# A change to a kernel

A Trainium2 kernel in raw Bass. Each change is traced through the code before it is run; then its result is given, and at the end why.

## The inputs

The reference program's inputs, by name, type and shape:

~~~text
L0_attn_x: float32 [32, 512, 256]
L0_attn_Wq: float32 [256, 256]
L0_attn_bq: float32 [256]
L0_attn_Wk: float32 [256, 256]
L0_attn_bk: float32 [256]
L0_attn_Wv: float32 [256, 256]
L0_attn_bv: float32 [256]
L0_attn_Wp: float32 [256, 256]
L0_attn_bp: float32 [256]
L0_attn_Wo: float32 [256, 256]
L0_attn_bo: float32 [256]
L0_attn_u: float32 [1, 16, 1, 16]
L0_attn_v: float32 [1, 16, 1, 16]
L0_ffn_gate_w: float32 [256, 8]
L0_ffn_w1: float32 [8, 256, 1024]
L0_ffn_w2: float32 [8, 1024, 256]
~~~

## The kernel

This version passes the check below. Parts that the changes do not touch are left out, as marked.

~~~python
from contextlib import ExitStack
import numpy as np
import concourse.bass as bass
from concourse import mybir
ALU = mybir.AluOpType
ACT = mybir.ActivationFunctionType
F32 = mybir.dt.float32
F32R = mybir.dt.float32r
BF16 = mybir.dt.bfloat16
U32 = mybir.dt.uint32
AX_X = mybir.AxisListType.X
P = 128
D = 256
DC = D // P
B = 32
S = 512
TT = S // P
H = 16
HD = D // H
NQ = 4
QH = H // NQ
GH = 2
ROWS = P // GH
COPIES = ROWS // HD
MH = P // HD
NE = 8
F = 1024
FC = F // P
CAP = 2 * S // NE
HALF = B // 2
GB = 4
NG = B // GB
EPS = 1e-5
NEG = -3.0e38
SPLITS = ((0, 0), (0, 1), (1, 0))
def wait(eng, sem, value):
    if isinstance(value, int) and value <= 0:
        return
    eng.wait_ge(sem, value)
def wait_alone(eng, sem, value):
    wait(eng, sem, value)
    if not isinstance(value, int):
        eng.nop(nofuse=True)
def first_apart(eng, n, body):
    body(0)
    with eng.Fori(1, n) as i:
        body(i)
def ends_apart(eng, n, body):
    body(0)
    with eng.Fori(1, n - 1) as i:
        body(i)
    body(n - 1)
class Memory:
    def __init__(self, nc, ctx, phase):
        self.nc, self.ctx, self.phase = nc, ctx, phase
    def sb(self, name, shape, dt=F32):
        return self.ctx.enter_context(self.nc.sbuf_tensor(f"{self.phase}_{name}", shape, dt))
    def ps(self, name, shape):
        return self.ctx.enter_context(self.nc.psum_tensor(f"{self.phase}_{name}", shape, F32))
    def sem(self, name):
        return self.ctx.enter_context(self.nc.semaphore(f"{self.phase}_{name}"))
def shape_constants():
    pos = np.arange(S, dtype=np.float32)
    idx = np.arange(D // 2, dtype=np.float32)
    inv = (np.float32(1.0) / np.float32(10000.0) ** (np.float32(2.0) * idx / np.float32(D))).astype(np.float32)
    ang = (pos[:, None] * inv[None, :]).astype(np.float32)
    sinusoid = np.ascontiguousarray(np.concatenate([np.sin(ang), np.cos(ang)], axis=-1).astype(np.float32).T)
    ident = np.eye(P, dtype=np.float32)
    first_row = (np.arange(2)[None, :] * HALF + np.arange(P)[:, None] // NE).astype(np.float32) * np.float32(S)
    picks_high = ((1, 1, 0, 0), (1, 0, 1, 0))
    spread = np.zeros((P, 2, 2, P), np.float32)
    for head in range(MH):
        for kind in range(2):
            for copy in range(COPIES):
                row = head % GH * ROWS + copy * HD
                spread[head * HD:(head + 1) * HD, kind, 1 - picks_high[kind][copy], row:row + HD] = np.eye(HD)
    return sinusoid, ident, first_row, spread
def attention_phase(nc, x, gate_w, w, consts, xn_d, xt_d, xs_d, att_d, sums_d, picks, chosen):
    sin_d, ident_d, first_row_d, spread_d = consts
    NS = 4
    PACK = P // 4
    EARLY = 3
    LEAD = 5
    LAG = 2
    NX = 8
    NW = 4
    BH = 2 * H
    QUADS = 2 * NQ
    GROUPS = BH // GH
    NG8 = H // GH
    TILES = BH // MH
    QUERIES, KEYS = 0, 1
    ITERS = B // 2
    with ExitStack() as ctx:
        m = Memory(nc, ctx, "att")
        ident = m.sb("ident", [P, P])
# ... lines 97 to 129 left out
        top, den, inv = (small[:, k * P:(k + 1) * P] for k in range(3))
# ... lines 131 to 172 left out
        const_in = m.sem("const_in")
        biased = m.sem("biased")
# ... lines 175 to 218 left out
        def even_group(kk, last):
            g = kk // GH + 1
            return g if kk % GH == 0 and not (last and g >= GROUPS) else None
        def odd_group(kk, last):
            g = (kk + 7) // GH
            return g if kk % GH == 1 and not (last and g >= GROUPS) else None
        def query_tile(kk, last):
            t = (kk + 3) // MH + 1
            return t if kk % MH == 5 and not (last and t >= TILES) else None
# ... lines 228 to 236 left out
        def lists_at(i, kk):
            return isinstance(i, int) and i == EARLY - 1 and kk == H + 1
        def of_slot(kk):
            return kk % NX, kk // NX
# ... lines 241 to 243 left out
        with nc.Block() as block:
            @block.sync
            def _(sp):
                def load_x(b):
                    sp.dma_start(xin[:, b % NS], x[b].rearrange("(p t) d -> p t d", t=TT)).then_inc(x_in[b % NS], 16)
# ... lines 249 to 313 left out
                def body(i):
                    first = isinstance(i, int) and i == 0
                    last = isinstance(i, int) and i == ITERS - 1
                    for kk in range(BH):
                        if not (last and kk + LEAD - 1 >= BH):
                            write_x(i, kk + LEAD - 1)
                        if not (last and kk + LEAD - 2 >= BH):
                            read_x(i, kk + LEAD - 2)
                        if kk % H == 4 and not last:
                            load_xt(i * 2 + 2 + kk // H)
                        if kk % QH == 0 and not (first and kk < 2 * QH):
                            store_o(i, kk // QH - 2)
# ... lines 326 to 336 left out
                def in_order(tile):
                    return tile.rearrange("p (q t) -> p t q", t=TT)
                def by_tile(tile):
                    return tile.rearrange("p (t q) -> p t q", t=TT)
# ... lines 341 to 377 left out
                def body(i):
                    last = isinstance(i, int) and i == ITERS - 1
                    for t in range(1, TILES + 1):
                        if not (last and t >= TILES):
                            keys(i, t)
                            with_u(i, t)
                        if t % 2 and not last:
                            split_xt(i * 2 + 2 + t // 2, t // 2)
                        if not (last and t + 1 >= TILES):
                            with_v(i, t + 1)
# ... lines 388 to 469 left out
                def body(i):
                    first = isinstance(i, int) and i == 0
                    last = isinstance(i, int) and i == ITERS - 1
                    for kk in range(BH):
                        positions = not (last and kk + LEAD >= BH)
                        queries = query_tile(kk - 1, last) if kk else None
                        keys = key_tile(kk - 1, last) if kk else None
                        if not (first and kk == 0):
                            exponential(i, kk - 1, 1)
                            exponential(i, kk - 1, 2)
                        if queries is not None:
                            keep_queries(i, queries)
                        if keys is not None:
                            keep_keys(i, keys)
                        if positions:
                            x_evacuate(i, kk + LEAD, 0)
                        if not (first and kk == 0):
                            exponential(i, kk - 1, 3)
                            exponential(i, kk, 0)
                        if positions:
                            x_evacuate(i, kk + LEAD, 1)
                        if not (first and kk < LAG):
                            t_evacuate(i, kk - LAG)
                        if kk % QH == 2 and not (first and kk < QH):
                            o_evacuate(i, kk // QH - 1)
# ... lines 495 to 630 left out
                def body(i):
                    first = isinstance(i, int) and i == 0
                    last = isinstance(i, int) and i == ITERS - 1
                    for kk in range(BH):
                        even, odd = even_group(kk, last), odd_group(kk, last)
                        values = values_at(kk, last)
                        turning = not (first and kk < LAG)
                        add(i, kk, 1)
                        add(i, kk, 2)
                        if turning:
                            t_evacuate(i, kk - LAG, 0)
                            t_evacuate(i, kk - LAG, 1)
                        if even is not None:
                            kd_evacuate(i, even)
                        if odd is not None:
                            qv_evacuate(i, odd)
                        add(i, kk, 3)
                        if not (last and kk == BH - 1):
                            add(i, kk + 1, 0)
                        if turning:
                            t_evacuate(i, kk - LAG, 2)
                        if even is not None:
                            qu_evacuate(i, even)
                        if values:
                            stage_v(i, *values)
                        if lists_at(i, kk):
                            keep_lists()
                        for n in picks_at(i, kk):
                            if n < 6 * (CAP // 8):
                                pick(n)
                            elif n == 6 * (CAP // 8):
                                list_tokens()
# ... lines 663 to 671 left out
            def _(pe):
# ... lines 673 to 712 left out
                def project_k(i, t):
                    project(1, t, k_full)
# ... lines 715 to 776 left out
                def turn(i, kk, c):
                    n = i * BH + kk
                    pe.wait_ge(exp_done, (n + 1) * TT)
                    if c == 1:
                        wait(pe, t_out_act, n)
                    else:
                        wait(pe, t_out_dve, n * (TT - 1) + max(c - 1, 0))
                    for t in range(TT):
                        ins = pe.transpose(tp[:, c % 2, t * P:(t + 1) * P], shifted[:, kk % NX, t, c * P:(c + 1) * P], ident[:, :])
                    ins.then_inc(t_full, 1)
                def times_values(i, kk):
                    n = i * BH + kk
                    pe.wait_ge(v_ready, (i * 2 + kk // H + 1) * 2)
                    if kk % QH == 0:
                        wait(pe, o_out, i * QUADS + kk // QH)
                    for c in range(TT):
                        if c < TT - 1:
                            pe.wait_ge(t_out_dve, n * (TT - 1) + c + 1)
                        else:
                            pe.wait_ge(t_out_act, n + 1)
                        for t in range(TT):
                            ins = pe.matmul(op[32 * t:32 * t + HD + 1, kk % QH * P:(kk % QH + 1) * P], val[:, kk // H % 2, c, kk % H, :],
                                            pt[:, c, t * P:(t + 1) * P], start=(c == 0), stop=(c == TT - 1))
                    ins.then_inc(o_full, 1)
                pe.wait_ge(gate_in, 32)
                for b in range(B):
# ... lines 803 to 805 left out
                    if b == 2:
                        pe.wait_ge(const_in, 16 * CONST_LOADS)
                    if b in (2, 3):
                        project_positions(b - 2)
# ... lines 810 to 867 left out
                def body(i):
                    first = isinstance(i, int) and i == 0
                    last = isinstance(i, int) and i == ITERS - 1
                    for kk in range(BH):
                        even, odd = even_group(kk, last), odd_group(kk, last)
                        values = values_at(kk, last)
                        turning = not (first and kk < LAG)
                        scores(i, kk, 0, last)
                        if not (first and kk < LAG + 1):
                            times_values(i, kk - LAG - 1)
                        if turning:
                            turn(i, kk - LAG, 0)
                            turn(i, kk - LAG, 1)
                        if even is not None:
                            if not (first and kk == 0):
                                odd_done(i, kk - 1, last)
                            if kk and odd_group(kk - 1, last) is None:
                                pe.wait_ge(qu_out, i * GROUPS + even)
                            spread_kd(i, even)
                        if odd is not None:
                            pe.wait_ge(qu_out, i * GROUPS + even_group(kk - 1, last) + 1)
                            spread_qv(i, odd)
                        scores(i, kk, 1, last)
                        if turning:
                            turn(i, kk - LAG, 2)
                            turn(i, kk - LAG, 3)
                        if even is not None:
                            pe.wait_ge(kd_out, i * GROUPS + even + 1)
                            spread_qu(i, even)
                        if odd is not None:
                            pe.wait_ge(qv_out, i * GROUPS + odd + 1)
                        if query_tile(kk, last) is not None:
                            project_q(i, query_tile(kk, last))
                        if key_tile(kk, last) is not None:
                            project_k(i, key_tile(kk, last))
                        if values:
                            project_v(i, *values)
                        if lists_at(i, kk):
                            pe.wait_ge(listed, 4)
                            for h in range(2):
                                pe.transpose(mp[:, h * P:(h + 1) * P], token[:, h], ident[:, :])
                                ins = pe.transpose(mp[:, (2 + h) * P:(3 + h) * P], best[:, h], ident[:, :])
                            ins.then_inc(back, 1)
# ... lines 911 to 918 left out
                        turn(ITERS, k - LAG, t)
                    times_values(ITERS, k - LAG)
CONST_LOADS = 3 + 4 + 5 + 1
def ffn_phase(nc, w1, w2, ident_d, xn_d, picks_t, probs_t, ffn_d, sums_d, inv_d):
    with ExitStack() as ctx:
        m = Memory(nc, ctx, "ffn")
        ident = m.sb("ident", [P, P])
        picks = picks_t[:, :].rearrange("p (b e) -> p b e", e=NE)
# ... lines 927 to 935 left out
        hp = m.sb("hp", [P, 2, 2, FC, S], F32R)
        ys = m.sb("ys", [P, 2, GB, D])
        sums = m.sb("sums", [P, B * H * S // P])
        up = m.ps("up", [P, 4, S])
        yp = m.ps("yp", [P, 2, S])
        tx = m.ps("tx", [P, DC, GB * CAP])
        ident_in = m.sem("ident_in")
# ... lines 943 to 956 left out
        x_low = m.sem("x_low")
# ... lines 958 to 961 left out
        y_full = m.sem("y_full")
        y_out = m.sem("y_out")
        y_stored = [m.sem(f"y_stored{s}") for s in range(2)]
        with nc.Block() as block:
            @block.sync
            def _(sp):
                def load_w(e):
                    wait_alone(sp, w1_low, e)
                    sp.dma_start(w1s[:, :, :], w1[bass.ds(e, 1)].rearrange("o (c p) f -> p (o c) f", p=P)).then_inc(w1_in, 16)
                    wait_alone(sp, w2_low, e)
                    sp.dma_start(w2s[:, :, :], w2[bass.ds(e, 1)].rearrange("o (c p) d -> p (o c) d", p=P)).then_inc(w2_in, 16)
                sp.dma_start(ident[:, :], ident_d).then_inc(ident_in, 16)
                load_w(0)
                sp.wait_ge(cleared, 1)
                for g in range(NG):
                    rows = ffn_d[g * GB * S:(g + 1) * GB * S].rearrange("(p k r) d -> p k (r d)", p=P, r=TT)
                    sp.dma_start(rows, zero[:, :].unsqueeze(1).to_broadcast([P, GB * S // P // TT, TT * D])).then_inc(zeroed[g], 16)
                flat = "b (g h) t -> (b g) (h t)"
                sp.dma_start(sums[:, :], sums_d.rearrange(flat, g=P // B)).then_inc(sums_in, 16)
                sp.wait_ge(inverted, 1)
                sp.dma_start(inv_d.rearrange(flat, g=P // B), sums[:, :]).then_inc(inv_stored, 16)
                load_w(1)
                with sp.Fori(2, NE) as e:
                    load_w(e)
                sp.wait_ge(inv_stored, 16)
            @block.gpsimd
            def _(pool):
                def gather(t):
                    e, g = t // NG, t % NG
                    wait_alone(pool, x_turned, t - 1)
                    for k in range(GB):
                        pool.indirect_dma_start(xg[:, g % 2, k], None, xn_d,
                                                bass.IndirectOffsetOnAxis(ap=picks[:, g * GB + k, e:e + 1], axis=0)
                                                ).then_inc(x_in[g % 2], 16)
                def scatter(t):
                    e, g = t // NG, t % NG
                    if e == 0:
                        wait_alone(pool, zeroed[g], 16)
                    for k in range(GB):
                        wait_alone(pool, y_out, t * GB + k + 1)
                        pool.indirect_dma_start(ffn_d, bass.IndirectOffsetOnAxis(ap=picks[:, g * GB + k, e:e + 1], axis=0),
                                                ys[:, g % 2, k], None, compute_op=ALU.add).then_inc(y_stored[g % 2], 16)
                gather(0)
                gather(1)
                pool.memset(zero[:, :], 0.0).then_inc(cleared, 1)
                for t in range(NE * NG):
                    if t + 2 < NE * NG:
                        gather(t + 2)
                    if t:
                        scatter(t - 1)
                scatter(NE * NG - 1)
                for s in range(2):
                    wait_alone(pool, y_stored[s], NE * NG // 2 * GB * 16)
            @block.scalar
            def _(act):
                def split_w(stage, parts, arrived, done, used, e, when):
                    act.wait_ge(arrived, (e + 1) * 16)
                    wait(act, used, when)
                    act.activation(parts[:, 0], stage[:, :, :], ACT.Copy).then_inc(done, 1)
                def split_x(e, g):
                    t = e * NG + g
                    act.wait_ge(x_turned, t + 1)
                    wait(act, up_full, (t - 1) * FC)
                    act.activation(xp[:, g % 2, 0], tx[:, :, :], ACT.Copy).then_inc(x_high, 1)
                def body(e):
                    last = isinstance(e, int) and e == NE - 1
                    split_w(w1s, w1p, w1_in, w1_high, up_full, e, e * (NG * FC))
                    for g in range(NG):
                        t = e * NG + g
                        for f in range(FC):
                            act.wait_ge(up_full, t * FC + f + 1)
                            if f == 0:
                                wait(act, y_full, (t - 1) * GB)
                            act.activation(hp[:, g % 2, 0, f], up[:, f % 4], ACT.Gelu_apprx_tanh).then_inc(h_high, 1)
                            wait(act, h_low, t * FC + f - 1)
                            act.activation(hf[:, f % 2], up[:, f % 4], ACT.Gelu_apprx_tanh).then_inc(h_full, 1)
                            if f == 2 and not (last and g == NG - 1):
                                split_x(e, g + 1)
                        if g == 0:
                            split_w(w2s, w2p, w2_in, w2_high, y_full, e, e * (NG * GB))
                split_x(0, 0)
                ends_apart(act, NE, body)
            @block.vector
            def _(dve):
                def split_x(e, g):
                    t = e * NG + g
                    dve.wait_ge(x_high, t + 1)
                    dve.tensor_tensor(xp[:, g % 2, 1], tx[:, :, :], xp[:, g % 2, 0].bitcast(F32), ALU.subtract).then_inc(x_low, 1)
                def y_evacuate(e, g, k):
                    t = e * NG + g
                    dve.wait_ge(y_full, t * GB + k + 1)
                    if k == 0:
                        wait(dve, y_stored[g % 2], (e * (NG // 2) + g // 2) * (GB * 16))
                    prob = probs[:, g % NG * GB + k, bass.ds(e + g // NG, 1)]
                    dve.tensor_scalar(ys[:, g % 2, k], yp[:, k % 2, 0:D], prob, None, ALU.mult).then_inc(y_out, 1)
                def body(e):
                    first = isinstance(e, int) and e == 0
                    last = isinstance(e, int) and e == NE - 1
                    dve.wait_ge(w1_high, e + 1)
                    dve.tensor_tensor(w1p[:, 1], w1s[:, :, :], w1p[:, 0].bitcast(F32), ALU.subtract).then_inc(w1_low, 1)
                    for g in range(NG):
                        t = e * NG + g
                        for f in range(FC):
                            dve.wait_ge(h_full, t * FC + f + 1)
                            dve.tensor_tensor(hp[:, g % 2, 1, f], hf[:, f % 2], hp[:, g % 2, 0, f].bitcast(F32),
                                              ALU.subtract).then_inc(h_low, 1)
                            if f == 2 and not (last and g == NG - 1):
                                split_x(e, g + 1)
                            if f % 2 and not (first and g == 0):
                                y_evacuate(e, g - 1, f // 2)
                        if g == 0:
                            dve.wait_ge(w2_high, e + 1)
                            dve.tensor_tensor(w2p[:, 1], w2s[:, :, :], w2p[:, 0].bitcast(F32), ALU.subtract).then_inc(w2_low, 1)
                        if g == 1 and first:
                            dve.wait_ge(sums_in, 16)
                            dve.reciprocal(sums[:, :], sums[:, :]).then_inc(inverted, 1)
                split_x(0, 0)
                ends_apart(dve, NE, body)
                for k in range(GB):
                    y_evacuate(NE, -1, k)
            @block.tensor
            def _(pe):
                def down(e, g, k, half):
                    t = e * NG + g
                    if half == 0:
                        if k == 0:
                            pe.wait_ge(h_low, (t + 1) * FC)
                            pe.wait_ge(w2_low, e + (1 if g >= 0 else 0))
                        wait(pe, y_out, t * GB + k - 1)
                    for f in range(4 * half, 4 * half + 4):
                        for s, (hi, wi) in enumerate(SPLITS):
                            ins = pe.matmul(yp[:, k % 2, 0:D], hp[:, g % 2, hi, f, k * CAP:(k + 1) * CAP], w2p[:, wi, f, :],
                                            start=(f == 0 and s == 0), stop=(f == FC - 1 and s == 2))
                    if half == 1:
                        ins.then_inc(y_full, 1)
                def turn(e, g):
                    t = e * NG + g
                    pe.wait_ge(x_in[g % 2], (e * (NG // 2) + g // 2 + 1) * (GB * 16))
                    wait(pe, x_low, t)
                    for c in range(DC):
                        for k in range(GB):
                            ins = pe.transpose(tx[:, c, k * CAP:(k + 1) * CAP], xg[:, g % 2, k, c * P:(c + 1) * P], ident[:, :])
                    ins.then_inc(x_turned, 1)
                def body(e):
                    first = isinstance(e, int) and e == 0
                    last = isinstance(e, int) and e == NE - 1
                    pe.wait_ge(w1_low, e + 1)
                    for g in range(NG):
                        t = e * NG + g
                        pe.wait_ge(x_low, t + 1)
                        for f in range(FC):
                            wait(pe, h_full, t * FC + f - 3)
                            for s, (wi, xi) in enumerate(SPLITS):
                                for c in range(DC):
                                    ins = pe.matmul(up[:, f % 4, :], w1p[:, wi, c, f * P:(f + 1) * P], xp[:, g % 2, xi, c, :],
                                                    start=(s == 0 and c == 0), stop=(s == 2 and c == DC - 1))
                            ins.then_inc(up_full, 1)
                            if f == 1 and not (last and g == NG - 1):
                                turn(e, g + 1)
                            if not (first and g == 0):
                                down(e, g - 1, f // 2, f % 2)
                pe.wait_ge(ident_in, 16)
                turn(0, 0)
                ends_apart(pe, NE, body)
                for k in range(GB):
                    down(NE, -1, k, 0)
                    down(NE, -1, k, 1)
def combine_phase(nc, x, Wo, bo, ffn_d, att_d, inv_d, out):
    NB = 4
    with ExitStack() as ctx:
        m = Memory(nc, ctx, "out")
        wo = m.sb("wo", [P, DC, D])
        bob = m.sb("bob", [P, D])
        att = m.sb("att", [P, NB, DC, S])
        inv = m.sb("inv", [P, NB, DC, S])
        xi = m.sb("xi", [P, NB, TT, D])
        acc = m.sb("acc", [P, NB, TT, D])
        xb = m.sb("xb", [P, NB, TT, D])
        ffn = m.sb("ffn", [P, NB, TT, D], BF16)
        res = m.sb("res", [P, NB, TT, D])
        ap = m.ps("ap", [P, 2, 2, 2, D])
        const_in = m.sem("const_in")
        b_in = [m.sem(f"b_in{s}") for s in range(NB)]
        divided = m.sem("divided")
        a_full = m.sem("a_full")
        a_out = m.sem("a_out")
        rounded = m.sem("rounded")
        biased = m.sem("biased")
        summed = m.sem("summed")
        stored = [m.sem(f"stored{s}") for s in range(NB)]
        with nc.Block() as block:
            @block.sync
            def _(sp):
                sp.dma_start(wo[:, :, :], Wo.rearrange("(c p) n -> p c n", p=P)).then_inc(const_in, 16)
                sp.dma_start(bob[:, :], bo.partition_broadcast(P)).then_inc(const_in, 16)
                def body(i):
                    for s in range(NB):
                        b = i * NB + s
                        wait_alone(sp, a_full, (b - NB + 1) * 2)
                        sp.dma_start(att[:, s], att_d[bass.ds(b, 1)].rearrange("o (c p) t -> p (o c) t", p=P)).then_inc(b_in[s], 16)
                        for c in range(DC):
                            heads = inv_d[bass.ds(b, 1), c * (H // DC):(c + 1) * (H // DC)]
                            sp.dma_start(inv[:, s, c], heads.rearrange("o h t -> (o h) t").unsqueeze(1).to_broadcast([H // DC, HD, S])
                                         ).then_inc(b_in[s], 16)
                        wait_alone(sp, biased, b - NB + 1)
                        sp.dma_start(xi[:, s], x[bass.ds(b, 1)].rearrange("o (p t) d -> p (o t) d", p=P)).then_inc(b_in[s], 16)
                        wait_alone(sp, rounded, b - NB + 1)
                        sp.dma_start(acc[:, s], ffn_d[bass.ds(b * S, S)].rearrange("(p t) d -> p t d", p=P)).then_inc(b_in[s], 16)
                first_apart(sp, B // NB, body)
            @block.gpsimd
            def _(pool):
                pool.wait_ge(const_in, 32)
                def body(i):
                    for s in range(NB):
                        b = i * NB + s
                        wait_alone(pool, b_in[s], (i + 1) * 80)
                        pool.tensor_tensor(att[:, s], att[:, s], inv[:, s], ALU.mult).then_inc(divided, 1)
                        wait_alone(pool, a_out, (b - NB + 1) * 2)
                        pool.tensor_tensor(xb[:, s], xi[:, s], bob[:, :].unsqueeze(1).to_broadcast([P, TT, D]), ALU.add).then_inc(biased, 1)
                first_apart(pool, B // NB, body)
            @block.vector
            def _(dve):
                def body(i):
                    for s in range(NB):
                        b = i * NB + s
                        dve.wait_ge(biased, b + 1)
                        wait(dve, stored[s], i * 16)
                        for k in range(2):
                            dve.wait_ge(a_full, b * 2 + k + 1)
                            dve.tensor_tensor(res[:, s, 2 * k:2 * k + 2], ap[:, s % 2, k], xb[:, s, 2 * k:2 * k + 2], ALU.add).then_inc(a_out, 1)
                        dve.wait_ge(a_out, b * 2 + 2)
                        dve.wait_ge(rounded, b + 1)
                        dve.tensor_tensor(res[:, s], res[:, s], ffn[:, s], ALU.add).then_inc(summed, 1)
                first_apart(dve, B // NB, body)
            @block.scalar
            def _(act):
                def store(b, s):
                    act.wait_ge(summed, b + 1)
                    act.dma_start(out[bass.ds(b, 1)].rearrange("o (p t) d -> p (o t) d", p=P), res[:, s]).then_inc(stored[s], 16)
                def body(i):
                    first = isinstance(i, int)
                    for s in range(NB):
                        b = i * NB + s
                        act.wait_ge(b_in[s], (i + 1) * 80)
                        wait(act, summed, b - NB + 1)
                        act.activation(ffn[:, s], acc[:, s], ACT.Copy).then_inc(rounded, 1)
                        if not (first and s == 0):
                            store(b - 1, (s - 1) % NB)
                first_apart(act, B // NB, body)
                store(B - 1, NB - 1)
                for s in range(NB):
                    act.wait_ge(stored[s], B // NB * 16)
            @block.tensor
            def _(pe):
                pe.wait_ge(const_in, 32)
                def body(i):
                    for s in range(NB):
                        b = i * NB + s
                        pe.wait_ge(divided, b + 1)
                        wait(pe, a_out, (b - 1) * 2)
                        for k in range(2):
                            for t in range(2):
                                tok = (2 * k + t) * P
                                for c in range(DC):
                                    ins = pe.matmul(ap[:, s % 2, k, t], att[:, s, c, tok:tok + P], wo[:, c], start=(c == 0), stop=(c == DC - 1))
                            ins.then_inc(a_full, 1)
                first_apart(pe, B // NB, body)
def build(nc, x, Wq, bq, Wk, bk, Wv, bv, Wp, bp, Wo, bo, u, v, gate_w, w1, w2, out):
    names = ("sinusoid", "ident", "first_row", "spread")
    c = {n: nc.inline_tensor(a, name=f"const_{n}").ap() for n, a in zip(names, shape_constants())}
    xn_d = nc.dram_tensor("xn_d", [B * S, D], F32).ap()
    xt_d = nc.dram_tensor("xt_d", [B, P, DC, S], F32).ap()
    ffn_d = nc.dram_tensor("ffn_d", [B * S, D], F32).ap()
    xs_d = nc.dram_tensor("xs_d", [S * P + 8 * S * (S + 1)], F32).ap()[S * P:].rearrange("(k n) -> k n", k=8)
    att_d = nc.dram_tensor("att_d", [B, D, S], F32).ap()
    sums_d = nc.dram_tensor("sums_d", [B, H, S], F32).ap()
    inv_d = nc.dram_tensor("inv_d", [B, H, S], F32).ap()
    weights = {"Wq": Wq, "Wk": Wk, "Wv": Wv, "Wp": Wp, "bq": bq, "bk": bk, "bv": bv, "bp": bp,
               "u": u.rearrange("a h b p -> (a h b p)"), "v": v.rearrange("a h b p -> (a h b p)")}
    with nc.sbuf_tensor("picks", [P, B * NE], U32) as picks, nc.sbuf_tensor("chosen", [P, B * NE], F32) as chosen:
        attention_phase(nc, x, gate_w, weights, (c["sinusoid"], c["ident"], c["first_row"], c["spread"]), xn_d, xt_d, xs_d,
                        att_d, sums_d, picks, chosen)
        ffn_phase(nc, w1, w2, c["ident"], xn_d, picks, chosen, ffn_d, sums_d, inv_d)
    combine_phase(nc, x, Wo, bo, ffn_d, att_d, inv_d, out)
_INS = ["L0_attn_x", "L0_attn_Wq", "L0_attn_bq", "L0_attn_Wk", "L0_attn_bk", "L0_attn_Wv", "L0_attn_bv", "L0_attn_Wp",
        "L0_attn_bp", "L0_attn_Wo", "L0_attn_bo", "L0_attn_u", "L0_attn_v", "L0_ffn_gate_w", "L0_ffn_w1", "L0_ffn_w2"]
_OUTS = [((B, S, D), "float32")]
def kernel(**inputs):
# ... lines 1250 to 1255 left out
    for name in _INS:
        a = _np.ascontiguousarray(inputs[name])
        arrays[f"in_{name}_dram"] = a
        args.append(nc.dram_tensor(f"in_{name}_dram", a.shape, _mybir.dt.from_np(a.dtype), kind="ExternalInput").ap())
    for i, (shape, dtype) in enumerate(_OUTS):
        dt = _mybir.dt.from_np(_np.dtype(dtype))
        args.append(nc.dram_tensor(f"out_{i}_dram", shape, dt, kind="ExternalOutput").ap())
# ... lines 1263 to 1267 left out
~~~

## The check

Each version is built for the chip and then run in the instruction-level simulator with its race detector on. The run must end, and the outputs must be finite and agree with the reference within bounds. A version can fail by a data race, a semaphore race, a deadlock, NaN or inf, wrong values, a read of memory that it has not written, or a refusal by the build. The simulator fills memory that was never written with NaN and refuses most reads of bytes that still belong to an earlier tile. The race detector takes semaphore waits and drains, with what follows from them, as order. Queue order serves between TensorE's matmuls and transposes, except in the row-tile case below; on another engine it does not order a compute instruction's write after an earlier compute instruction's read, whatever the distance. It also counts as data races, when nothing orders them, two engines on one PSUM bank and 32-partition quadrant, reads included; two matmuls from different row tiles of one tiling mode into one bank and quadrant; and two Pool instructions in which different Q7 cores both read or both write the same 16 partitions, the cores being counted from each operand's start partition. A wait on an engine's compute instruction covers its earlier compute instructions. Most reads of SBUF or PSUM bytes last written under another tensor's name are refused, padding included.

## Change 1, to the kernel above

~~~diff
--- before.py
+++ after.py
@@ -919,7 +919,8 @@
                         turn(ITERS, k - LAG, t)
                     times_values(ITERS, k - LAG)
 CONST_LOADS = 3 + 4 + 5 + 1
-def ffn_phase(nc, w1, w2, ident_d, xn_d, picks_t, probs_t, ffn_d, sums_d, inv_d):
+def ffn_phase(nc, x, Wo, bo, w1, w2, ident_d, xn_d, picks_t, probs_t, ffn_d, att_d, sums_d, inv_d, mid_d, out):
+    MIX = 1
     with ExitStack() as ctx:
         m = Memory(nc, ctx, "ffn")
         ident = m.sb("ident", [P, P])
@@ -936,6 +937,14 @@
         hp = m.sb("hp", [P, 2, 2, FC, S], F32R)
         ys = m.sb("ys", [P, 2, GB, D])
         sums = m.sb("sums", [P, B * H * S // P])
+        wo = m.sb("wo", [P, DC, D])
+        bob = m.sb("bob", [P, D])
+        heads = m.sb("heads", [P, 2 * 2, DC, S])
+        tokens = m.sb("tokens", [P, 2 * 2, TT, D])
+        yb = m.sb("yb", [P, 2, TT, D], BF16)
+        att, inv = heads[:, 0:2], heads[:, 2:4]
+        xi, mid = tokens[:, 0:2], tokens[:, 2:4]
+        ysum = heads[:, :, :, :].rearrange("p n c t -> p n (c t)").rearrange("p n (t d) -> p n t d", t=TT)
         up = m.ps("up", [P, 4, S])
         yp = m.ps("yp", [P, 2, S])
         tx = m.ps("tx", [P, DC, GB * CAP])
@@ -962,6 +971,28 @@
         y_full = m.sem("y_full")
         y_out = m.sem("y_out")
         y_stored = [m.sem(f"y_stored{s}") for s in range(2)]
+        wo_in = m.sem("wo_in")
+        m_in = [m.sem(f"m_in{s}") for s in range(2)]
+        divided = m.sem("divided")
+        biased = m.sem("biased")
+        a_full = m.sem("a_full")
+        m_out = m.sem("m_out")
+        m_stored = [m.sem(f"m_stored{s}") for s in range(2)]
+        r_in = [m.sem(f"r_in{n}") for n in range(GB)]
+        rounded = m.sem("rounded")
+        summed = m.sem("summed")
+        stored = [m.sem(f"stored{n}") for n in range(GB)]
+        ap = tx[:, :, :].rearrange("p c t -> p (c t)").rearrange("p (t d) -> p t d", t=TT)
+        def experts(eng, body):
+            body(0)
+            body(MIX)
+            with eng.Fori(MIX + 1, MIX + B // NG) as e:
+                body(e, mixing=True)
+            with eng.Fori(MIX + B // NG, NE - 1) as e:
+                body(e)
+            body(NE - 1)
+        def mix_at(e, mixing):
+            return mixing or (isinstance(e, int) and e == MIX)
         with nc.Block() as block:
             @block.sync
             def _(sp):
@@ -980,10 +1011,60 @@
                 sp.dma_start(sums[:, :], sums_d.rearrange(flat, g=P // B)).then_inc(sums_in, 16)
                 sp.wait_ge(inverted, 1)
                 sp.dma_start(inv_d.rearrange(flat, g=P // B), sums[:, :]).then_inc(inv_stored, 16)
+                sp.dma_start(wo[:, :, :], Wo.rearrange("(c p) n -> p c n", p=P)).then_inc(wo_in, 16)
+                sp.dma_start(bob[:, :], bo.partition_broadcast(P)).then_inc(wo_in, 16)
                 load_w(1)
-                with sp.Fori(2, NE) as e:
-                    load_w(e)
                 sp.wait_ge(inv_stored, 16)
+                def load_mid(b, s):
+                    wait_alone(sp, a_full, b - 1)
+                    sp.dma_start(att[:, s], att_d[bass.ds(b, 1)].rearrange("o (c p) t -> p (o c) t", p=P)).then_inc(m_in[s], 16)
+                    for c in range(DC):
+                        of_c = inv_d[bass.ds(b, 1), c * (H // DC):(c + 1) * (H // DC)]
+                        sp.dma_start(inv[:, s, c], of_c.rearrange("o h t -> (o h) t").unsqueeze(1).to_broadcast([H // DC, HD, S])
+                                     ).then_inc(m_in[s], 16)
+                    wait_alone(sp, m_out, b - 1)
+                    sp.dma_start(xi[:, s], x[bass.ds(b, 1)].rearrange("o (p t) d -> p (o t) d", p=P)).then_inc(m_in[s], 16)
+                def store_mid(b, s):
+                    wait_alone(sp, m_out, b + 1)
+                    sp.dma_start(mid_d[bass.ds(b, 1)].rearrange("o (p t) d -> p (o t) d", p=P), mid[:, s]).then_inc(m_stored[s], 16)
+                def load_sums(g):
+                    for k in range(GB):
+                        wait(sp, stored[k], g * 16)
+                        sp.dma_start(tokens[:, k], mid_d[g * GB + k].rearrange("(p t) d -> p t d", p=P)).then_inc(r_in[k], 16)
+                    sp.wait_ge(y_stored[g % 2], ((NE - 1) * NG // 2 + g // 2 + 1) * GB * 16)
+                    for k in range(GB):
+                        b = g * GB + k
+                        wait(sp, rounded, (g - 1) * GB + k + 1)
+                        sp.dma_start(ysum[:, k], ffn_d[b * S:(b + 1) * S].rearrange("(p t) d -> p t d", p=P)).then_inc(r_in[k], 16)
+                def store_out(g):
+                    for k in range(GB):
+                        b = g * GB + k
+                        sp.wait_ge(summed, b + 1)
+                        sp.dma_start(out[b].rearrange("(p t) d -> p t d", p=P), tokens[:, k]).then_inc(stored[k], 16)
+                def body(e, mixing=False):
+                    last = isinstance(e, int) and e == NE - 1
+                    if isinstance(e, int) and e == 0:
+                        return
+                    if not last and not mix_at(e, mixing):
+                        load_w(e + 1)
+                    if mix_at(e, mixing):
+                        for g in range(NG):
+                            b = (e - MIX) * NG + g
+                            load_mid(b, g % 2)
+                            if g == 1:
+                                load_w(e + 1)
+                            if not (isinstance(e, int) and g == 0):
+                                store_mid(b - 1, (g - 1) % 2)
+                    if last:
+                        store_mid(B - 1, 1)
+                        for s in range(2):
+                            sp.wait_ge(m_stored[s], B // 2 * 16)
+                        for g in range(NG):
+                            load_sums(g)
+                            store_out(g)
+                experts(sp, body)
+                for k in range(GB):
+                    sp.wait_ge(stored[k], NG * 16)
             @block.gpsimd
             def _(pool):
                 def gather(t):
@@ -1001,12 +1082,20 @@
                         wait_alone(pool, y_out, t * GB + k + 1)
                         pool.indirect_dma_start(ffn_d, bass.IndirectOffsetOnAxis(ap=picks[:, g * GB + k, e:e + 1], axis=0),
                                                 ys[:, g % 2, k], None, compute_op=ALU.add).then_inc(y_stored[g % 2], 16)
+                def prepare(b):
+                    pool.wait_ge(m_in[b % 2], (b // 2 + 1) * 64)
+                    pool.tensor_tensor(att[:, b % 2], att[:, b % 2], inv[:, b % 2], ALU.mult).then_inc(divided, 1)
+                    pool.tensor_tensor(xi[:, b % 2], xi[:, b % 2], bob[:, :].unsqueeze(1).to_broadcast([P, TT, D]), ALU.add).then_inc(biased, 1)
                 gather(0)
                 gather(1)
                 pool.memset(zero[:, :], 0.0).then_inc(cleared, 1)
                 for t in range(NE * NG):
                     if t + 2 < NE * NG:
                         gather(t + 2)
+                    if t == MIX * NG:
+                        pool.wait_ge(wo_in, 32)
+                    if MIX * NG <= t < MIX * NG + B:
+                        prepare(t - MIX * NG)
                     if t:
                         scatter(t - 1)
                 scatter(NE * NG - 1)
@@ -1023,7 +1112,12 @@
                     act.wait_ge(x_turned, t + 1)
                     wait(act, up_full, (t - 1) * FC)
                     act.activation(xp[:, g % 2, 0], tx[:, :, :], ACT.Copy).then_inc(x_high, 1)
-                def body(e):
+                def round_sum(g, k):
+                    b = g * GB + k
+                    act.wait_ge(r_in[k], (g + 1) * 32)
+                    wait(act, summed, b - 1)
+                    act.activation(yb[:, k % 2], ysum[:, k], ACT.Copy).then_inc(rounded, 1)
+                def body(e, mixing=False):
                     last = isinstance(e, int) and e == NE - 1
                     split_w(w1s, w1p, w1_in, w1_high, up_full, e, e * (NG * FC))
                     for g in range(NG):
@@ -1037,10 +1131,15 @@
                             act.activation(hf[:, f % 2], up[:, f % 4], ACT.Gelu_apprx_tanh).then_inc(h_full, 1)
                             if f == 2 and not (last and g == NG - 1):
                                 split_x(e, g + 1)
+                            if last and g >= 2 and f >= 4:
+                                round_sum(g - 2, f - 4)
                         if g == 0:
                             split_w(w2s, w2p, w2_in, w2_high, y_full, e, e * (NG * GB))
                 split_x(0, 0)
-                ends_apart(act, NE, body)
+                experts(act, body)
+                for g in (NG - 2, NG - 1):
+                    for k in range(GB):
+                        round_sum(g, k)
             @block.vector
             def _(dve):
                 def split_x(e, g):
@@ -1054,7 +1153,16 @@
                         wait(dve, y_stored[g % 2], (e * (NG // 2) + g // 2) * (GB * 16))
                     prob = probs[:, g % NG * GB + k, bass.ds(e + g // NG, 1)]
                     dve.tensor_scalar(ys[:, g % 2, k], yp[:, k % 2, 0:D], prob, None, ALU.mult).then_inc(y_out, 1)
-                def body(e):
+                def mid_evacuate(b, s):
+                    dve.wait_ge(biased, b + 1)
+                    dve.wait_ge(a_full, b + 1)
+                    wait(dve, m_stored[s], (b // 2) * 16 if isinstance(b, int) else (b - s) * 8)
+                    dve.tensor_tensor(mid[:, s], ap, xi[:, s], ALU.add).then_inc(m_out, 1)
+                def add_sum(g, k):
+                    b = g * GB + k
+                    dve.wait_ge(rounded, b + 1)
+                    dve.tensor_tensor(tokens[:, k], tokens[:, k], yb[:, k % 2], ALU.add).then_inc(summed, 1)
+                def body(e, mixing=False):
                     first = isinstance(e, int) and e == 0
                     last = isinstance(e, int) and e == NE - 1
                     dve.wait_ge(w1_high, e + 1)
@@ -1069,6 +1177,10 @@
                                 split_x(e, g + 1)
                             if f % 2 and not (first and g == 0):
                                 y_evacuate(e, g - 1, f // 2)
+                            if f == 6 and mix_at(e, mixing):
+                                mid_evacuate((e - MIX) * NG + g, g % 2)
+                            if last and g >= 2 and f >= 4:
+                                add_sum(g - 2, f - 4)
                         if g == 0:
                             dve.wait_ge(w2_high, e + 1)
                             dve.tensor_tensor(w2p[:, 1], w2s[:, :, :], w2p[:, 0].bitcast(F32), ALU.subtract).then_inc(w2_low, 1)
@@ -1076,9 +1188,12 @@
                             dve.wait_ge(sums_in, 16)
                             dve.reciprocal(sums[:, :], sums[:, :]).then_inc(inverted, 1)
                 split_x(0, 0)
-                ends_apart(dve, NE, body)
+                experts(dve, body)
                 for k in range(GB):
                     y_evacuate(NE, -1, k)
+                for g in (NG - 2, NG - 1):
+                    for k in range(GB):
+                        add_sum(g, k)
             @block.tensor
             def _(pe):
                 def down(e, g, k, half):
@@ -1094,17 +1209,28 @@
                                             start=(f == 0 and s == 0), stop=(f == FC - 1 and s == 2))
                     if half == 1:
                         ins.then_inc(y_full, 1)
-                def turn(e, g):
+                def times_wo(e, g, b):
+                    pe.wait_ge(divided, b + 1)
+                    pe.wait_ge(x_low, e * NG + g + 2)
+                    for t in range(TT):
+                        for c in range(DC):
+                            ins = pe.matmul(ap[:, t], att[:, g % 2, c, t * P:(t + 1) * P], wo[:, c], start=(c == 0), stop=(c == DC - 1))
+                    ins.then_inc(a_full, 1)
+                def turn(e, g, after_mix=None):
                     t = e * NG + g
                     pe.wait_ge(x_in[g % 2], (e * (NG // 2) + g // 2 + 1) * (GB * 16))
                     wait(pe, x_low, t)
+                    if after_mix is not None:
+                        wait(pe, m_out, after_mix + 1)
                     for c in range(DC):
                         for k in range(GB):
                             ins = pe.transpose(tx[:, c, k * CAP:(k + 1) * CAP], xg[:, g % 2, k, c * P:(c + 1) * P], ident[:, :])
                     ins.then_inc(x_turned, 1)
-                def body(e):
+                def body(e, mixing=False):
                     first = isinstance(e, int) and e == 0
                     last = isinstance(e, int) and e == NE - 1
+                    if isinstance(e, int) and e == MIX:
+                        pe.wait_ge(wo_in, 32)
                     pe.wait_ge(w1_low, e + 1)
                     for g in range(NG):
                         t = e * NG + g
@@ -1117,115 +1243,17 @@
                                                     start=(s == 0 and c == 0), stop=(s == 2 and c == DC - 1))
                             ins.then_inc(up_full, 1)
                             if f == 1 and not (last and g == NG - 1):
-                                turn(e, g + 1)
+                                turn(e, g + 1, (e - MIX) * NG + g - 1 if mix_at(e, mixing) else None)
+                            if f == 5 and mix_at(e, mixing):
+                                times_wo(e, g, (e - MIX) * NG + g)
                             if not (first and g == 0):
                                 down(e, g - 1, f // 2, f % 2)
                 pe.wait_ge(ident_in, 16)
                 turn(0, 0)
-                ends_apart(pe, NE, body)
+                experts(pe, body)
                 for k in range(GB):
                     down(NE, -1, k, 0)
                     down(NE, -1, k, 1)
-def combine_phase(nc, x, Wo, bo, ffn_d, att_d, inv_d, out):
-    NB = 4
-    with ExitStack() as ctx:
-        m = Memory(nc, ctx, "out")
-        wo = m.sb("wo", [P, DC, D])
-        bob = m.sb("bob", [P, D])
-        att = m.sb("att", [P, NB, DC, S])
-        inv = m.sb("inv", [P, NB, DC, S])
-        xi = m.sb("xi", [P, NB, TT, D])
-        acc = m.sb("acc", [P, NB, TT, D])
-        xb = m.sb("xb", [P, NB, TT, D])
-        ffn = m.sb("ffn", [P, NB, TT, D], BF16)
-        res = m.sb("res", [P, NB, TT, D])
-        ap = m.ps("ap", [P, 2, 2, 2, D])
-        const_in = m.sem("const_in")
-        b_in = [m.sem(f"b_in{s}") for s in range(NB)]
-        divided = m.sem("divided")
-        a_full = m.sem("a_full")
-        a_out = m.sem("a_out")
-        rounded = m.sem("rounded")
-        biased = m.sem("biased")
-        summed = m.sem("summed")
-        stored = [m.sem(f"stored{s}") for s in range(NB)]
-        with nc.Block() as block:
-            @block.sync
-            def _(sp):
-                sp.dma_start(wo[:, :, :], Wo.rearrange("(c p) n -> p c n", p=P)).then_inc(const_in, 16)
-                sp.dma_start(bob[:, :], bo.partition_broadcast(P)).then_inc(const_in, 16)
-                def body(i):
-                    for s in range(NB):
-                        b = i * NB + s
-                        wait_alone(sp, a_full, (b - NB + 1) * 2)
-                        sp.dma_start(att[:, s], att_d[bass.ds(b, 1)].rearrange("o (c p) t -> p (o c) t", p=P)).then_inc(b_in[s], 16)
-                        for c in range(DC):
-                            heads = inv_d[bass.ds(b, 1), c * (H // DC):(c + 1) * (H // DC)]
-                            sp.dma_start(inv[:, s, c], heads.rearrange("o h t -> (o h) t").unsqueeze(1).to_broadcast([H // DC, HD, S])
-                                         ).then_inc(b_in[s], 16)
-                        wait_alone(sp, biased, b - NB + 1)
-                        sp.dma_start(xi[:, s], x[bass.ds(b, 1)].rearrange("o (p t) d -> p (o t) d", p=P)).then_inc(b_in[s], 16)
-                        wait_alone(sp, rounded, b - NB + 1)
-                        sp.dma_start(acc[:, s], ffn_d[bass.ds(b * S, S)].rearrange("(p t) d -> p t d", p=P)).then_inc(b_in[s], 16)
-                first_apart(sp, B // NB, body)
-            @block.gpsimd
-            def _(pool):
-                pool.wait_ge(const_in, 32)
-                def body(i):
-                    for s in range(NB):
-                        b = i * NB + s
-                        wait_alone(pool, b_in[s], (i + 1) * 80)
-                        pool.tensor_tensor(att[:, s], att[:, s], inv[:, s], ALU.mult).then_inc(divided, 1)
-                        wait_alone(pool, a_out, (b - NB + 1) * 2)
-                        pool.tensor_tensor(xb[:, s], xi[:, s], bob[:, :].unsqueeze(1).to_broadcast([P, TT, D]), ALU.add).then_inc(biased, 1)
-                first_apart(pool, B // NB, body)
-            @block.vector
-            def _(dve):
-                def body(i):
-                    for s in range(NB):
-                        b = i * NB + s
-                        dve.wait_ge(biased, b + 1)
-                        wait(dve, stored[s], i * 16)
-                        for k in range(2):
-                            dve.wait_ge(a_full, b * 2 + k + 1)
-                            dve.tensor_tensor(res[:, s, 2 * k:2 * k + 2], ap[:, s % 2, k], xb[:, s, 2 * k:2 * k + 2], ALU.add).then_inc(a_out, 1)
-                        dve.wait_ge(a_out, b * 2 + 2)
-                        dve.wait_ge(rounded, b + 1)
-                        dve.tensor_tensor(res[:, s], res[:, s], ffn[:, s], ALU.add).then_inc(summed, 1)
-                first_apart(dve, B // NB, body)
-            @block.scalar
-            def _(act):
-                def store(b, s):
-                    act.wait_ge(summed, b + 1)
-                    act.dma_start(out[bass.ds(b, 1)].rearrange("o (p t) d -> p (o t) d", p=P), res[:, s]).then_inc(stored[s], 16)
-                def body(i):
-                    first = isinstance(i, int)
-                    for s in range(NB):
-                        b = i * NB + s
-                        act.wait_ge(b_in[s], (i + 1) * 80)
-                        wait(act, summed, b - NB + 1)
-                        act.activation(ffn[:, s], acc[:, s], ACT.Copy).then_inc(rounded, 1)
-                        if not (first and s == 0):
-                            store(b - 1, (s - 1) % NB)
-                first_apart(act, B // NB, body)
-                store(B - 1, NB - 1)
-                for s in range(NB):
-                    act.wait_ge(stored[s], B // NB * 16)
-            @block.tensor
-            def _(pe):
-                pe.wait_ge(const_in, 32)
-                def body(i):
-                    for s in range(NB):
-                        b = i * NB + s
-                        pe.wait_ge(divided, b + 1)
-                        wait(pe, a_out, (b - 1) * 2)
-                        for k in range(2):
-                            for t in range(2):
-                                tok = (2 * k + t) * P
-                                for c in range(DC):
-                                    ins = pe.matmul(ap[:, s % 2, k, t], att[:, s, c, tok:tok + P], wo[:, c], start=(c == 0), stop=(c == DC - 1))
-                            ins.then_inc(a_full, 1)
-                first_apart(pe, B // NB, body)
 def build(nc, x, Wq, bq, Wk, bk, Wv, bv, Wp, bp, Wo, bo, u, v, gate_w, w1, w2, out):
     names = ("sinusoid", "ident", "first_row", "spread")
     c = {n: nc.inline_tensor(a, name=f"const_{n}").ap() for n, a in zip(names, shape_constants())}
@@ -1236,13 +1264,13 @@
     att_d = nc.dram_tensor("att_d", [B, D, S], F32).ap()
     sums_d = nc.dram_tensor("sums_d", [B, H, S], F32).ap()
     inv_d = nc.dram_tensor("inv_d", [B, H, S], F32).ap()
+    mid_d = nc.dram_tensor("mid_d", [B, S, D], F32).ap()
     weights = {"Wq": Wq, "Wk": Wk, "Wv": Wv, "Wp": Wp, "bq": bq, "bk": bk, "bv": bv, "bp": bp,
                "u": u.rearrange("a h b p -> (a h b p)"), "v": v.rearrange("a h b p -> (a h b p)")}
     with nc.sbuf_tensor("picks", [P, B * NE], U32) as picks, nc.sbuf_tensor("chosen", [P, B * NE], F32) as chosen:
         attention_phase(nc, x, gate_w, weights, (c["sinusoid"], c["ident"], c["first_row"], c["spread"]), xn_d, xt_d, xs_d,
                         att_d, sums_d, picks, chosen)
-        ffn_phase(nc, w1, w2, c["ident"], xn_d, picks, chosen, ffn_d, sums_d, inv_d)
-    combine_phase(nc, x, Wo, bo, ffn_d, att_d, inv_d, out)
+        ffn_phase(nc, x, Wo, bo, w1, w2, c["ident"], xn_d, picks, chosen, ffn_d, att_d, sums_d, inv_d, mid_d, out)
 _INS = ["L0_attn_x", "L0_attn_Wq", "L0_attn_bq", "L0_attn_Wk", "L0_attn_bk", "L0_attn_Wv", "L0_attn_bv", "L0_attn_Wp",
         "L0_attn_bp", "L0_attn_Wo", "L0_attn_bo", "L0_attn_u", "L0_attn_v", "L0_ffn_gate_w", "L0_ffn_w1", "L0_ffn_w2"]
 _OUTS = [((B, S, D), "float32")]
~~~

### Trace

1. Hunks in order.
 - Signature: `ffn_phase` takes x, Wo, bo, att_d, mid_d and out; `MIX = 1`.
 - SBUF: wo, bob, heads (att, inv, later ysum), tokens (xi, mid), yb.
 - Semaphores: wo_in, m_in, divided, biased, a_full, m_out, m_stored, r_in, rounded, summed, stored. `ap` is a view of PSUM tx. `experts` replaces `ends_apart`.
 - Sync: wo and bob loads, load_mid, store_mid, load_sums, store_out; load_w moves into the body.
 - Pool: prepare. Scalar: round_sum. Vector: mid_evacuate, add_sum.
 - Tensor: times_wo, and `turn` gains a wait.
 - combine_phase is removed, with its own block; build adds mid_d.

2. Loop ranges. NG = 32/4 = 8 and B//NG = 4. `experts` runs 0, then 1 (mixing as an int), Fori 2..4 with mixing=True, Fori 5..6, then 7. Mixing covers 4 × 8 = 32 batches, b = (e-1)*8+g. Weights: load_w(0) and load_w(1) come before the loop, 2..5 at g == 1 of e = 1..4, 6 and 7 at e = 5, 6. Each is loaded once.

3. Space. New per-partition sizes: wo 2 KiB, bob 1, heads 4*2*512*4 = 16, tokens 16, yb 4: 39 KiB. The declarations in lines 927 to 935 are left out. Sizes read from their uses (w1s, w2s 8 each, w1p, w2p 16 each, xg 8, xp 16, hf 4, zero 4), with hp 64, ys 8, sums 8, ident 0.5 and picks/chosen 2, give about 162.5. The sum is about 201.5 KiB, against roughly 208 usable by the Trainium skill's SBUF page. PSUM stays at 4+2+2 banks, since `ap` adds none.

4. Does `ap` fit the banks? tx is 2 × 512 fp32. `ap[:, t]` is 256 columns: t = 0, 1 in the first bank, 2, 3 in the second. `start=(c == 0)` for t = 1 clears bits in the first bank, but the t = 0 group has already finished both its matmuls, so only bits of finished data go. By the PSUM page's zero-region rule no sum is lost.

5. tx is shared by turn, the two split_x reads, times_wo and mid_evacuate. For e=1, g=0: turn(1,1) runs at f = 1, the Scalar copy and Vector subtract at f = 2, then times_wo at f = 5 waits `x_low, e*NG+g+2` = 10, meaning t = 9 has been split. x_high is ordered inside that. Then mid_evacuate(0) at f = 6 waits a_full 1. At g=1, turn(1,2) waits `m_out` for after_mix+1 = 1, so batch 0 has left. A middle trip, e=3, g=0: after_mix = 15, wait m_out 16, batch 15 out.

6. Leaving the mixing range is the suspicious edge. turn(5,0) at e=4, g=7 waits m_out 31; times_wo(31) follows. turn(5,1), at e=5, g=0, f=1, carries `None`, and its `x_low` wait of 41 was already met at Vector's f = 2 of the previous group, before mid_evacuate(31). Could the transposes overwrite what Vector still reads? The body of e=5 opens with `pe.wait_ge(w1_low, e + 1)` = 6. That increment comes from Vector's w1p subtract in body(5), issued after mid_evacuate(31), and a wait on an engine's compute instruction covers its earlier compute instructions. The edge is ordered.

7. Slots att, inv, xi, with s = b%2. load_mid(b) waits a_full b-1, so batch b-2 was multiplied; Pool's reading of inv came before through divided. xi waits m_out b-1, so batch b-2's addition is done. For b = 0, 1 the waits are ≤ 0 and drop out. mid slot s: Vector waits m_stored[s] at (b//2)*16 or (b-s)*8; for b = 31, 30*8 = 240, the 15 stores of b = 1..29. m_in counts 1+2+1 DMAs = 64 per batch, and the next batch in that slot starts only after Pool's full wait, so no partial increments mix.

8. Does Sync, being in order, close a cycle? store_mid(b-1) waits m_out b; load_mid(b+1) then follows. Batch b-1 depends on load_mid(b-1), issued earlier. At g == 1, load_w(e+1) waits w1_low and w2_low e+1; the latter comes at the end of Vector's g == 0, which needs only batch (e-1)*8, already loaded. Early on, load_w(1) waits body(0); `inverted` comes from Vector in g == 1 of e=0. inv_stored is waited on before inv_d is read.

9. Pool at t: gather(t+2) waits x_turned t+1, produced in PE group t-1; prepare(t-8); scatter(t-1), whose y_out arises in group t. PE needs divided in group t at f = 5, and prepare stands before that scatter, so no cycle. prepare(b) needs load_mid(b), which needs m_out b-1, from group t-2. The in-place multiply and the bias addition use the same partitions for input and output, so each Q7 core keeps its own; bob is covered by `wo_in, 32` at t = 8.

10. Last expert. load_sums(0) writes all four tokens and ysum slots. store_mid(31) waited m_out 32 (att, inv, xi free) and both m_stored reached 256 (mid free, mid_d complete). Names stay heads and tokens. ffn_d rows of group g wait y_stored[g%2] at (28+g//2+1)*64: 1856 for g=0, 2048 for g=7. Scatters of g+2 in the same parity cannot add early, since y_evacuate waits that same value first.

11. Does early reading of ffn_d race with other groups' scatters? Rows of group g are b*S..; the picks are per batch, with first_row giving b*S, though list_tokens is left out. Zeroing of later groups already runs beside scatters of group 0 under per-group semaphores, which a whole-tensor view of an indirect destination would have flagged. By rows, the accesses are disjoint.

12. Cycle in the last body: at g=2, f=4, Scalar's round_sum(0,0) waits r_in[0] 32. That needs scatter(56), Pool iteration 57, whose y_out values come in Vector's group 1. No later group is needed. summed 1..4 come in group 2, then store_out(0), then load_sums(1), whose scatter(57) needs y_out from group 2, f = 7, before group 3, f = 4. At each f, Scalar issues hf before round_sum, so Vector's h_full wait is free. The tail does groups 6 and 7 after the final y_evacuate; Scalar waits, Vector still has scatter(63)'s inputs ahead of add_sum. It drains.

13. yb[k%2]: Scalar waits summed b-1, so b-2 was consumed. ysum reload waits rounded (g-1)*4+k+1; tokens reload waits stored g*16. add_sum reads tokens[k] through rounded, which followed the full r_in of (g+1)*32, both DMAs.

14. Values: token order p*4+t for x, ffn_d, mid_d and out, and `t*P` columns of att, match the removed combine code (tok=(2k+t)*P beside xb row 2k+t). Rounding through BF16 and the sum order are the same. Vector takes one PSUM input only; Pool sees no PSUM.

15. Nothing found stays open. The riskiest access is turn(5,1) over batch 31's PSUM result, closed by `pe.wait_ge(w1_low, e + 1)`. Remaining doubt lies in the unprinted allocation sizes and in register use of the longer Sync loop. The forecast is a pass.

Verdict before the run: it passes the check (chance of passing: 83 in 100).

### Result

The version passed the check. It also gave the right result on a Trainium2 chip.

## Why change 1 passed

A near version deadlocked:

~~~text
DeadlockException: Deadlock detected!
simulate(): machine quiescent with 19 timeline(s) still parked — deadlock:
  core 0 I-22623: parked on SemWait { wait: SyncWait { sync_type: semaphore, id: 206, ant_name: Some("ffn_inverted"), wait_mode: sem_ge_imm, wait_value: Some(1), wait_reg: None }, receive_overhead_ns: 0 }
  core 0 I-23167: parked on SemWait { wait: SyncWait { sync_type: semaphore, id: 227, ant_name: Some("ffn_wo_in"), wait_mode: sem_ge_imm, wait_value: Some(32), wait_reg: None }, receive_overhead_ns: 8 }
[cut]
~~~

From that version to this one:

~~~diff
--- before.py
+++ after.py
@@ -1090,8 +1090,9 @@
                 gather(1)
                 pool.memset(zero[:, :], 0.0).then_inc(cleared, 1)
-                pool.wait_ge(wo_in, 32)
                 for t in range(NE * NG):
                     if t + 2 < NE * NG:
                         gather(t + 2)
+                    if t == MIX * NG:
+                        pool.wait_ge(wo_in, 32)
                     if MIX * NG <= t < MIX * NG + B:
                         prepare(t - MIX * NG)
~~~

The place most easily broken is Pool's one-time wait for Wo and bo, which also sits in the path of the gathers. Sync issues both loads only after `sp.wait_ge(inverted, 1)`. Vector makes that increment at the end of its loop body for e = 0, g = 1. In that group, at f = 2, it must run `split_x(0, 2)`, which needs `turn(0, 2)`, which waits for `x_in[0]` at 128. That count needs `gather(2)`, issued by Pool in trip t = 0.

The passing code puts the wait under `if t == MIX * NG:`. By t = 8 Pool has issued gathers 2 to 10 and scatters 0 to 6, so nothing before `inverted` needs an instruction behind the wait. It still precedes `prepare(0)`, the first use of `bob`.

The near version waited before the loop, where only `gather(0)` and `gather(1)` had been issued. This closes the ring wo_in, inverted, gather(2), wo_in. Its message shows waits parked on `ffn_inverted` at 1 and `ffn_wo_in` at 32. The engines are not named; likely Sync and Pool. The deciding rule is this: Pool's queue is in order, so nothing behind a blocked wait is issued.

The trace in hindsight. The forecast was right. Step 9 carried most of the Pool argument: gather and prepare in trip t need only earlier groups, scatter needs group t but stands behind prepare, and `wo_in, 32` covers `bob`. It did not follow that wait back through `inverted` to `gather(2)`, the ring the near version closed; step 8 only noted where `inverted` arises. Step 15 named turn(5,1) as the riskiest access, and its `w1_low` of 6 does order it. Step 3 rested partly on sizes inferred from uses, and the accepted build settles the space doubt. Step 11 rested on the unseen list_tokens and a guess about how indirect destinations are viewed; the pass shows that no conflict was reported there.

To carry over. When a one-time wait is added to a queue that also feeds a pipeline, trace the awaited increment back through every engine, and check that none of its prerequisites is issued later on the waiting queue.
